# A change to a kernel

A Trainium2 kernel in raw Bass. Each change is traced through the code before it is run; then its result is given, and at the end why.

## The inputs

From the reference program:

~~~python
kernel_name = 'mk_decoder_postln_d1_seqx_r4_1db7b8'
~~~

The reference program's inputs, by name, type and shape:

~~~text
x: float32 [8, 512, 256]
ctx_1024: float32 [8, 512, 256]
L0_attn_Wq: float32 [256, 256]
L0_attn_Wkv: float32 [256, 512]
L0_attn_q_g: float32 [16]
L0_attn_q_b: float32 [16]
L0_attn_k_g: float32 [16]
L0_attn_k_b: float32 [16]
L0_attn_Wwin: float32 [256, 32]
L0_attn_bwin: float32 [32]
L0_attn_Wout: float32 [256, 256]
L0_ffn_router_w: float32 [8, 256]
L0_ffn_expert_w1: float32 [8, 1024, 256]
L0_ffn_expert_w2: float32 [8, 256, 1024]
~~~

## The kernel

This version passes the check below. Parts that the changes do not touch are left out, as marked.

~~~python
from contextlib import ExitStack
import concourse.bass as bass
from concourse import mybir
F32 = mybir.dt.float32
I32 = mybir.dt.int32
U32 = mybir.dt.uint32
BF16 = mybir.dt.bfloat16
F16 = mybir.dt.float16
ALU = mybir.AluOpType
ACT = mybir.ActivationFunctionType
AX = mybir.AxisListType
P = 128
B, L, E = 8, 512, 256
# ... lines 14 to 18 left out
CHUNK = T // P
# ... lines 20 to 49 left out
AT_IDENT = 0
# ... lines 51 to 89 left out
def past(t, k):
    return not isinstance(t, int) or t >= k
def group(ap, g):
    return ap[:, g * GROUP:(g + 1) * GROUP]
def row(ap, t):
    return ap[:, bass.ds(t, 1)]
def decoder_layer(nc, x, x_steps, ctx, ctx_t, Wq, Wkv, q_g, q_b, k_g, k_b, Wwin, bwin, Wout,
                  router_t, w1_t, w2_t, shape_consts, out):
    stack = ExitStack()
    with stack:
# ... lines 100 to 130 left out
        ident = consts[:, AT_IDENT:AT_IDENT + P]
# ... lines 132 to 195 left out
        w1_scale, w2_scale, up_scale, hid_scale, y_scale1, y_scale2 = (w_scale[:, k:k + 1] for k in range(6))
        w_exp = carve(mid, scale_at + 8, 2).bitcast(I32)
        assert scale_at + 10 <= 2 * K * E
        gate_col = next_low("experts", 4, 1)
        rows = next_low("experts", 4, E)
        rows_hi = next_low("experts", 2, E // 2).bitcast(F16)
        rows_lo = next_low("experts", 2, E // 2).bitcast(F16)
        hid = next_low("experts", 2, F)
        hid_hi = next_low("experts", 2, F // 2).bitcast(F16)
        hid_lo = next_low("experts", 2, F // 2).bitcast(F16)
        y_side = next_low("experts", 2, E)
        y_rows = next_low("experts", 4, E)
        assert low_used["experts"] <= LOW - EW // 2
        sum3 = next_low("end", 4, QT, E)
        out_rows = next_low("end", 2, QT, E)
        stats3 = next_low("end", 2, QT, 6)
        mean3 = next_low("end", 4, QT)
        rstd3 = next_low("end", 4, QT)
        q_all = carve(big, 0, CHUNK, E)
        k_all = carve(big, CHUNK * E, ROWS, E)
        v_all = carve(big, (CHUNK + ROWS) * E, ROWS, E)
        qk_prod = mid[:, 0:K * E]
        av_prod = [carve(mid, K * E, W0, E), carve(mid, (K + W0) * E, K - W0, E)]
        av_last = [carve(mid, 0, W0, E), carve(mid, W0 * E, K - W0, E)]
        x_step = carve(mid, 0, 2, X_QUAD, C, P)
        act_qk = carve(mid, K * E, 2, 2 * E)
        cen_qk = carve(mid, (K + 4) * E, 2, 2 * E)
        sq_qk = carve(mid, (K + 8) * E, 2, 2 * E)
        head_r = carve(mid, (K + 12) * E, GROUP, 2 * H)
        gate = next_low("window", CHUNK, H, R + 1)
        gains = next_low("window", 2, D)
        win_bias = next_low("window", 2 * H)
        query_rstd = next_low("window", 2, GROUP, H)
        w_out = next_low("window", C, E)
        biases = next_low("window", 2, D)
        sharp = next_low("window", CHUNK // 2, H)
        res_sum = next_low("window", CHUNK)
        neg_mean = next_low("window", CHUNK)
        res_spread = next_low("window", CHUNK)
        mean1 = next_low("window", CHUNK)
        rstd1 = next_low("window", CHUNK)
        score = next_low("window", 2, K * H)
        prob = next_low("window", 2, K * H)
        peak = next_low("window", 2, H)
        total = next_low("window", 2, H)
        inv_total = next_low("window", 2, H)
        win = carve(low, low_used["window"], CHUNK, 2 * H)
        w_piece = next_low("window", 2, PIECE)
        w_squares = next_low("window", 2, PIECES)
        w_sum = next_low("window", 2)
        w_in = carve(low, low_used["window"], C, QKVW)
        mixed_t = next_low("window", 2, C, P)
        tanh_y = next_low("window", 2, E)
        x_res = next_low("window", 2, E)
        y_sb = next_low("window", 2, E)
        psum = stack.enter_context(nc.psum_tensor("psum", [P, 8, 512], F32))
        q_psum = psum[:, 2:4, 0:E]
# ... lines 253 to 258 stand in the diff
        head_var = [psum[:, 6 - j % 2, 0:GROUP * 2 * H].rearrange("p (n x) -> p n x", x=2 * H) for j in range(GROUPS)]
        head_root = [psum[:, 6 - j % 2, 256:256 + GROUP * 2 * H].rearrange("p (n x) -> p n x", x=2 * H) for j in range(GROUPS)]
        key_rstd = psum[:, 6, K * H + H:K * H + H + GROUP * H].rearrange("p (n h) -> p n h", h=H)
        win_sig = psum[:, 7, 0:CHUNK // 2 * 2 * H].rearrange("p (n x) -> p n x", x=2 * H)
        count_psum = psum[:, 4, 0:P]
        count_beside = sem("count_beside")
        weights_loaded = sem("weights_loaded")
        fills_made = sem("fills_made")
        halo_zeroed = sem("halo_zeroed")
        w_in_loaded = sem("w_in_loaded")
        gains_loaded = sem("gains_loaded")
        x_first_loaded = sem("x_first_loaded")
        win_biased = sem("win_biased")
        win_silu = sem("win_silu")
        win_bias_beside = sem("win_bias_beside")
        gate_arg_made = sem("gate_arg_made")
        x_step_loaded = [sem("x_step_loaded0"), sem("x_step_loaded1")]
        qkv_done = sem("qkv_done")
        silu_done = sem("silu_done")
        centred = sem("centred")
        squared = sem("squared")
        var_done = sem("var_done")
        halo_loaded = sem("halo_loaded")
        sig_done = sem("sig_done")
        gained = sem("gained")
        var_eps = sem("var_eps")
        root_done = sem("root_done")
        gate_done = sem("gate_done")
        rstd_heads = sem("rstd_heads")
        q_scaled = sem("q_scaled")
        newton_step = sem("newton_step")
        k_scaled = sem("k_scaled")
        k_ready = sem("k_ready")
        q_ready = sem("q_ready")
        width_done = sem("width_done")
        gate_arg = sem("gate_arg")
        score_ready = sem("score_ready")
        exp_done = sem("exp_done")
        inv_ready = sem("inv_ready")
        av_ready = sem("av_ready")
        av_used = sem("av_used")
        mixed_copied = sem("mixed_copied")
        y_done = sem("y_done")
        tanh_done = sem("tanh_done")
        x1_last = sem("x1_last")
        norm1_shift = sem("norm1_shift")
        norm1_step = sem("norm1_step")
        last_prob = sem("last_prob")
        last_av_ready = sem("last_av_ready")
        y_parts = sem("y_parts")
        x_res_loaded = [sem("x_res_loaded0"), sem("x_res_loaded1")]
        res_mean_made = sem("res_mean_made")
        res_squared = sem("res_squared")
        res_kept = sem("res_kept")
        moment_step = sem("moment_step")
        mean_added = sem("mean_added")
        var_made = sem("var_made")
        rstd_ready = sem("rstd_ready")
# ... lines 317 to 320 left out
        silu_y_made = sem("silu_y_made")
        res_summed = sem("res_summed")
# ... lines 323 to 395 left out
        x1_loaded = [sem("x1_loaded0"), sem("x1_loaded1")]
        ctx_loaded = [sem("ctx_loaded0"), sem("ctx_loaded1")]
        out_stored = [sem("out_stored0"), sem("out_stored1")]
        rows_loaded = [sem("rows_loaded0"), sem("rows_loaded1"), sem("rows_loaded2"), sem("rows_loaded3")]
        x2_stored = [sem("x2_stored0"), sem("x2_stored1")]
        y_loaded = [sem(f"y_loaded{v}") for v in range(4)]
        y_added = sem("y_added")
        block = stack.enter_context(nc.Block())
        @block.sync
        def _(sp):
            for c in range(C):
                for w, a in ((Wq, 0), (Wkv, E), (Wwin, 3 * E)):
                    sp.dma_start(w_in[:, c, a:a + w.shape[1]], w[c * P:(c + 1) * P, :]).then_inc(w_in_loaded, 16)
                if c == 0:
                    sp.dma_start(x_step[:, 0, 0:1], x_steps[ORDER[0]:ORDER[0] + 1].rearrange("a (c q) p -> q a c p", q=P)
                                 ).then_inc(x_first_loaded, 16)
            def load_x_steps(m):
                first = 1 if m == 0 else 0
                if m >= 2:
                    sp.wait_ge(qkv_done, X_QUAD * (m - 1))
                t = ORDER[X_QUAD * m]
                sp.dma_start(x_step[:, m % 2, first:X_QUAD].rearrange("q a c p -> q (a c) p"),
                             x_steps[t + first:t + X_QUAD].rearrange("a (c q) p -> q (a c) p", q=P)
                             ).then_inc(x_step_loaded[m % 2], 16)
            load_x_steps(0)
            for m, (g, b) in enumerate(((q_g, q_b), (k_g, k_b))):
                sp.dma_start(gains[:, m, :], g.partition_broadcast(P)).then_inc(gains_loaded, 16)
                sp.dma_start(biases[:, m, :], b.partition_broadcast(P)).then_inc(gains_loaded, 16)
            sp.dma_start(win_bias, bwin.partition_broadcast(P)).then_inc(gains_loaded, 16)
            load_x_steps(1)
            sp.dma_start(consts[:, :], shape_consts).then_inc(weights_loaded, 16)
            for c in range(C):
                sp.dma_start(w_out[:, c, :], Wout[c * P:(c + 1) * P, :]).then_inc(weights_loaded, 16)
            sp.dma_start(router_w[:, :, :], router_t.rearrange("(c p) n -> p c n", p=P)).then_inc(weights_loaded, 16)
            for m in range(2, 6):
                load_x_steps(m)
            def load_halos(kv):
                for left in (True, False):
                    if kv is k_all:
                        sp.wait_ge(k_ready, K_PIECES * (1 if left else 2))
                    for b in range(B):
                        a, z = b * PER, (b + 1) * PER
                        if left:
                            sp.dma_start(kv[a + 1:z, 0:R, :], kv[a:z - 1, CHUNK:CHUNK + R, :]).then_inc(halo_loaded, 16)
                        else:
                            sp.dma_start(kv[a:z - 1, R + CHUNK:ROWS, :], kv[a + 1:z, R:2 * R, :]).then_inc(halo_loaded, 16)
            sp.wait_ge(halo_zeroed, 4)
            sp.wait_ge(silu_done, 2 * GROUP)
            load_halos(v_all)
            for m in range(6, CHUNK // X_QUAD):
                load_x_steps(m)
            load_halos(k_all)
            sp.wait_ge(sig_done, 2)
            def load_x_res(t, u, i):
                if past(t, 1):
                    sp.wait_ge(w_squared, 2 * t)
                for k, w in enumerate((w1_t, w2_t)):
# ... lines 453 to 459 stand in the diff
                if a < PARTS[3][0]:
                    sp.wait_ge(x1_ready, z)
                else:
                    sp.wait_ge(x1_last, z - PARTS[3][0])
                sp.dma_start(x1_chunk[:, a:z, :], q_all[:, a:z, :]).then_inc(x1_stored, 16)
            def load_sequence(b, u, i):
                if past(b, 2):
                    sp.wait_ge(sum2_done, QT * (b - 1))
                rows_of = "a (t p) e -> p (a t) e"
                if past(b, 2):
                    sp.wait_ge(x2t_done, b - 1)
                    sp.wait_ge(x2_ready, QT * (b - 1))
                else:
                    sp.wait_ge(x1_stored, 16 * len(PARTS))
                sp.dma_start(x1_n[:, u], x1_seq[bass.ds(b, 1)].rearrange(rows_of, p=P)).then_inc(x1_loaded[u], 16)
                sp.dma_start(ctx_ts[:, u], ctx_t[bass.ds(b, 1)].rearrange("a (c p) l -> p (a c) l", p=P)).then_inc(ctx_loaded[u], 16)
                sp.dma_start(ctx_sb[:, u], ctx[bass.ds(b, 1)].rearrange(rows_of, p=P)).then_inc(ctx_loaded[u], 16)
                for k, (w, x) in enumerate(((w1_t, F), (w2_t, E))):
                    sp.dma_start(w_f32[:, bass.ds(b, 1), k, :].rearrange("p a (r x) -> p (a r) x", x=x),
                                 w[bass.ds(b, 1)].rearrange("a (r p) x -> p (a r) x", p=P)).then_inc(w_loaded, 16)
                if past(b, 1):
                    store_x2(b - 1, 1 - u)
            def store_x2(b, u):
                sp.wait_ge(x2_ready, QT * (b + 1))
                sp.dma_start(x2_seq[bass.ds(b, 1)].rearrange("a (t p) e -> p (a t) e", p=P),
                             x2[:, bass.ds(QT * b, QT), :]).then_inc(x2_stored[u], 16)
            steps(sp, B, load_sequence)
            store_x2(B - 1, 1)
            for u in (0, 1):
                sp.wait_ge(x2_stored[u], 16 * (B // 2))
            sp.dma_start(sum_dram[0:T, :].rearrange("(p s) e -> p (s e)", p=P),
                         x2_dram.rearrange("(p s) e -> p (s e)", p=P)).then_inc(f_tables_stored, 16)
            sp.dma_start(sum_dram[T:T + P, :], x2_dram[0:P, :]).then_inc(f_tables_stored, 16)
            sp.wait_ge(gates_copied, 1)
            sp.dma_start(gate_dram.rearrange("(j p) a -> j (p a)", p=P),
                         gates_t[0:TOP * TILES, :]).then_inc(f_tables_stored, 16)
            def load_sums(g, v):
                if g >= 4:
                    sp.wait_ge(out_ready, QT * (g - 3))
                sp.dma_start(sum3[:, v], sum_group[g].rearrange("(p t) e -> p t e", p=P)).then_inc(y_loaded[v], 16)
            sp.wait_ge(y_added, 16 * SLOTS)
            for g in range(TILES // QT):
                load_sums(g, g % 4)
            for u in (0, 1):
                sp.wait_ge(out_stored[u], 16 * (TILES // QT // 2))
        @block.tensor
        def _(pe):
            pe.wait_ge(w_in_loaded, 16 * 3 * C)
            def project(n, u):
                quad, at = n // X_QUAD, n % X_QUAD
                if n == 0:
                    pe.wait_ge(x_first_loaded, 16)
                elif n == 1 or at == 0:
                    pe.wait_ge(x_step_loaded[quad % 2], 16 * (quad // 2 + 1))
                if n >= 2:
                    pe.wait_ge(silu_done, n - 1)
                for c in range(C):
                    nc.tensor.matmul(psum[:, u, :], x_step[:, quad % 2, at, c, :], w_in[:, c, 0:512],
                                     start=(c == 0), stop=(c == C - 1))
                for c in range(C):
                    last = nc.tensor.matmul(psum[:, 2 + u, 0:QKVW - 512], x_step[:, quad % 2, at, c, :], w_in[:, c, 512:QKVW],
                                            start=(c == 0), stop=(c == C - 1))
                last.then_inc(qkv_done, 1)
            for n in range(CHUNK):
                project(n, n % 2)
            pe.wait_ge(silu_done, CHUNK)
            pe.wait_ge(weights_loaded, 16 * (2 + C))
            pe.wait_ge(fills_made, 2)
            def mix(t, u, i, products=av_prod, ready=av_ready):
                if past(t, 2):
                    pe.wait_ge(mixed_copied, t - 1)
                for half, (a, n) in enumerate(((0, W0), (W0, K - W0))):
                    pe.wait_ge(ready, 2 * t + half + 1 if ready is av_ready else half + 1)
                    for w in range(n):
                        for c in range(C):
                            last = nc.tensor.matmul(psum[:, u, c * P:(c + 1) * P], products[half][:, w, c * P:(c + 1) * P],
                                                    ident, start=(a + w == 0 and c == 0),
                                                    stop=(a + w == K - 1 and c == C - 1), skip_group_check=True)
                    last.then_inc(av_used, 1)
# ... lines 539 to 551 stand in the diff
            def transpose_x1(u, c):
                for t in range(QT):
                    last = nc.tensor.transpose(psum[:, 4 + c, t * P:(t + 1) * P], x1_n[:, u, t, c * P:(c + 1) * P], ident)
                last.then_inc(x1t_done, 1)
            def attend(b, u, i, more=True):
                pe.wait_ge(ctx_loaded[u], 32 * i + 32)
                pe.wait_ge(tok_copied, 2 * b + 2)
                for t in range(QT):
                    if past(b, 1):
                        pe.wait_ge(exp2_done, QT * b - QT + t + 1)
                    for c in range(C):
                        last = nc.tensor.matmul(psum[:, t, 0:(t + 1) * P], x1_t[:, c, t * P:(t + 1) * P],
                                                ctx_ts[:, u, c, 0:(t + 1) * P], start=(c == 0), stop=(c == C - 1))
                    last.then_inc(s_done, 1)
                    if t == QT - 2 and past(b, 1):
                        transpose_x2(b - 1, 1 - u)
                if past(b, 1):
                    route(b - 1)
                for t in range(QT + 1):
                    if t < QT:
                        pe.wait_ge(exp2_done, QT * b + t + 1)
                        if t >= 2:
                            pe.wait_ge(pt_copied, QT * b + t - 1)
                        elif past(b, 1):
                            pe.wait_ge(pt_copied, QT * b + t - 1)
                        for k in range(t + 1):
                            last = nc.tensor.transpose(psum[:, 4 + t % 2, k * P:(k + 1) * P],
                                                       probs[:, t % 2, k * P:(k + 1) * P], ident)
                        last.then_inc(pt_done, 1)
                    if t:
                        q = t - 1
                        pe.wait_ge(pt_copied, QT * b + q + 1)
                        if q >= 2:
                            pe.wait_ge(sum2_done, QT * b + q - 1)
                        elif past(b, 1):
                            pe.wait_ge(logits_copied, b)
                        for k in range(q + 1):
                            last = nc.tensor.matmul(psum[:, 6 + q % 2, 0:E], probs_t[:, q % 2, k, :], ctx_sb[:, u, k, :],
                                                    start=(k == 0), stop=(k == q))
                        last.then_inc(av_done, 1)
                        if more and q == QT - 2:
                            pe.wait_ge(x1_loaded[1 - u], 16 * (i + u) + 16)
                            transpose_x1(1 - u, 0)
                        if more and q == QT - 1:
                            transpose_x1(1 - u, 1)
            def transpose_x2(b, b_u):
                pe.wait_ge(normed2, QT * (b + 1))
                for c in range(C):
                    for t in range(QT):
                        last = nc.tensor.transpose(psum[:, 6 + c, t * P:(t + 1) * P],
                                                   x1_n[:, b_u, t, c * P:(c + 1) * P], ident)
                last.then_inc(x2t_done, 1)
            def route(b):
                pe.wait_ge(x2t_copied, b + 1)
                for t in range(QT):
                    for c in range(C):
                        last = nc.tensor.matmul(psum[:, 7, t * N_EXP:(t + 1) * N_EXP], x2_t[:, c, t * P:(t + 1) * P],
# ... lines 609 to 633 left out
            nc.tensor.transpose(psum[0:TOP * TILES, 3, 0:P], top_v.rearrange("p k t -> p (k t)"), ident).then_inc(gates_turned, 1)
# ... lines 635 to 638 left out
            def transpose_rows(s, v, i):
                pe.wait_ge(rows_loaded[v], 16 * i + 16)
                for c in range(C):
                    last = nc.tensor.transpose(psum[:, v % 2, c * P:(c + 1) * P], rows[:, v, c * P:(c + 1) * P], ident)
# ... lines 643 to 650 left out
            def down(u, e, j):
                both = w_parts[:, bass.ds(e, 1), 2:4, j * E:(j + 1) * E].rearrange("p a k n -> p (a k) n")
                high = w_parts[:, bass.ds(e, 1), 2:3, j * E:(j + 1) * E].rearrange("p a k n -> p (a k) n")
                nc.tensor.matmul(psum[:, 6 + u, :], hid_hi[:, u, j * P:(j + 1) * P], both, start=(j == 0), stop=False,
                                 skip_group_check=True)
                return nc.tensor.matmul(psum[:, 6 + u, E:2 * E], hid_lo[:, u, j * P:(j + 1) * P], high, start=False,
                                        stop=(j == FB - 1), skip_group_check=True)
# ... lines 658 to 693 left out
        def _(act):
# ... lines 695 to 699 left out
            def silu(n, u):
# ... lines 701 to 705 left out
                nc.scalar.activation(win[:, n, :], psum[:, 2 + u, E:E + 2 * H], ACT.Copy).then_inc(silu_done, 1)
# ... lines 707 to 711 left out
            def win_silus(k):
                act.wait_ge(win_biased, k + 1)
                nc.scalar.activation(win[:, half_of(k), :], win[:, half_of(k), :], ACT.Silu).then_inc(win_silu, 1)
            def win_sigmoids(k):
                act.wait_ge(win_silu, k + 1)
                nc.scalar.activation(win_sig, win[:, half_of(k), :], ACT.Sigmoid).then_inc(sig_done, 1)
            def gates(k):
                act.wait_ge(gate_arg, k + 1)
                nc.scalar.activation(gate[:, half_of(k)], gate[:, half_of(k)], ACT.Sigmoid).then_inc(gate_done, 1)
            for n in range(CHUNK):
                silu(n, n % 2)
                if n:
                    square(n - 1, (n - 1) % 2)
                if n % GROUP == 1 and n > GROUP:
                    head_roots(n // GROUP - 1)
                if n == 2 * GROUP + 2:
                    win_silus(0)
                if n == 2 * GROUP + 4:
                    win_sigmoids(0)
            def mixed_out(t, u):
                act.wait_ge(av_used, 2 * t + 2)
                if past(t, 2):
                    act.wait_ge(y_done, t - 1)
                nc.scalar.activation(mixed_t[:, u], psum[:, u:u + 1, 0:C * P].rearrange("p a (c n) -> p (a c) n", n=P),
                                     ACT.Copy).then_inc(mixed_copied, 1)
                act.wait_ge(y_done, t + 1)
                if past(t, 2):
                    act.wait_ge(res_summed, t - 1)
                nc.scalar.activation(tanh_y[:, u, :], psum[:, 4 + u, 0:E], ACT.Tanh, scale=0.5).then_inc(tanh_done, 1)
                nc.scalar.activation(y_sb[:, u, :], psum[:, 4 + u, 0:E], ACT.Copy)
                act.wait_ge(tanh_done, t + 1)
                nc.scalar.activation(tanh_y[:, u, :], tanh_y[:, u, :], ACT.Copy, scale=0.5, bias=0.5).then_inc(y_parts, 1)
            def copy_queries(t, u):
                if past(t, 2):
                    act.wait_ge(qk_multiplied, t - 1)
                if isinstance(t, int) and t % GROUP == 0:
                    act.wait_ge(q_ready, 2 * order_of_group(t // GROUP) + 2)
                nc.scalar.activation(q_psum[:, u:u + 1, :], row(q_all, t), ACT.Copy).then_inc(q_beside, 1)
            def window(t, u, i, more=True):
                act.wait_ge(score_ready, t + 1)
                nc.scalar.activation(score[:, u, :], score[:, u, :], ACT.Exp, scale=SCALE).then_inc(exp_done, 1)
                if more:
                    copy_queries(t + 2, u)
                if past(t, 2):
                    mixed_out(t - 2, u)
                if past(t, 3):
                    keep(t - 3, 1 - u)
                if past(t, 4):
                    take_mean(t - 4)
                if past(t, LAG):
                    norm1(t - LAG)
                if past(t, 4):
                    take_spread(t - 4)
                square_weights(t, u, i)
            def square_weights(t, u, i):
                act.wait_ge(w_piece_loaded, 32 * t + 32)
                for k in range(2):
                    nc.scalar.activation(w_piece[:, k, :], w_piece[:, k, :], ACT.Square,
# ... lines 770 to 776 stand in the diff
                nc.scalar.activation(neg_mean[:, bass.ds(t, 1)], res_sum[:, bass.ds(t, 1)], ACT.Copy,
                                     scale=-1.0 / E).then_inc(res_mean_made, 1)
            def take_spread(t):
                act.wait_ge(res_mean_made, t + 1)
                if past(t, 1):
                    act.wait_ge(res_squared, t)
                nc.scalar.activation(squares_beside, q_all[:, bass.ds(t, 1), :].rearrange("p a e -> p (a e)"), ACT.Square,
                                     bias=neg_mean[:, bass.ds(t, 1)],
                                     accum_out=res_spread[:, bass.ds(t, 1)]).then_inc(res_squared, 1)
            def norm1(t):
                if not isinstance(t, int) or t % GROUP == 0:
                    act.wait_ge(norm1_shift, t // GROUP + 1)
                nc.scalar.activation(row(q_all, t), row(q_all, t), ACT.Identity, bias=mean1[:, bass.ds(t, 1)],
                                     scale=rstd1[:, bass.ds(t, 1)]).then_inc(x1_ready, 1)
            act.wait_ge(silu_done, CHUNK)
            act.wait_ge(q_ready, 2 * order_of_group(0) + 2)
            for t in range(2):
                copy_queries(t, t)
            square(CHUNK - 1, 1)
            win_silus(1)
            gates(0)
            win_sigmoids(1)
            head_roots(GROUPS - 1)
            gates(1)
            steps(act, LAG, window, LAG)
            steps(act, CHUNK - 2, window, LAG, LAG)
            for t in range(CHUNK - 2, CHUNK):
                window(t, t % 2, t // 2, more=False)
            for t in range(CHUNK - LAG, PARTS[2][1]):
                norm1(t)
            keep(CHUNK - 3, 1)
            take_mean(CHUNK - 4)
            mixed_out(CHUNK - 2, 0)
            take_spread(CHUNK - 4)
            take_mean(CHUNK - 3)
            take_spread(CHUNK - 3)
            mixed_out(CHUNK - 1, 1)
            keep(CHUNK - 2, 0)
            take_mean(CHUNK - 2)
            take_spread(CHUNK - 2)
            keep(CHUNK - 1, 1)
            take_mean(CHUNK - 1)
            take_spread(CHUNK - 1)
            def copy_x1t(b):
                for c in range(C):
                    act.wait_ge(x1t_done, 2 * b + c + 1)
                    if past(b, 2):
                        act.wait_ge(router_done, b - 1)
                    nc.scalar.activation(x1_t[:, c, :], psum[:, 4 + c, :], ACT.Copy).then_inc(tok_copied, 1)
            def attend(b, u, i, more=True):
                if past(b, 2):
                    high_part(b - 2, 1)
                def exp(t):
                    act.wait_ge(peak_ready, 2 * b + t // (QT // 2) + 1)
                    if t >= 2:
                        act.wait_ge(pt_done, QT * b + t - 1)
                    elif past(b, 1):
                        act.wait_ge(pt_done, QT * b + t - 1)
                    nc.scalar.activation(probs[:, t % 2, 0:(t + 1) * P], psum[:, t, 0:(t + 1) * P], ACT.Exp,
                                         bias=bias2[:, u, t:t + 1], scale=1.0 / E ** 0.5,
                                         accum_out=row_sum[:, u, t:t + 1]).then_inc(exp2_done, 1)
                def copy(t):
                    act.wait_ge(pt_done, QT * b + t + 1)
                    if t < 2 and past(b, 1):
                        act.wait_ge(router_done, b)
                    if t >= 2:
                        act.wait_ge(av_done, QT * b + t - 1)
                    elif past(b, 1):
                        act.wait_ge(av_done, QT * b + t - 1)
                    nc.scalar.activation(probs_t[:, t % 2, 0:t + 1, :], psum[:, 4 + t % 2, 0:(t + 1) * P].rearrange(
                        "p (k n) -> p k n", n=P), ACT.Copy).then_inc(pt_copied, 1)
                if past(b, 1):
                    keep_x2(b - 1, 1 - u)
                    x2_transposed(b - 1)
                exp(0)
                exp(1)
                if past(b, 1):
                    high_part(b - 1, 0)
                copy(0)
                exp(2)
                copy(1)
                exp(3)
                copy(2)
                copy(3)
                if more:
                    copy_x1t(b + 1)
            def high_part(e, k):
                act.wait_ge(w_scaled, 1)
                act.wait_ge(w_loaded, 32 * e + 32)
                if k or past(e, 1):
                    act.wait_ge(w_low_made, 2 * e + k)
                nc.scalar.activation(w_high[:, bass.ds(e, 1), k, 0:EW], w_f32[:, bass.ds(e, 1), k, :],
                                     ACT.Copy, scale=w_scale[:, k:k + 1]).then_inc(w_high_made, 1)
            def keep_x2(b, u):
                act.wait_ge(normed2, QT * (b + 1))
                nc.scalar.activation(x2[:, bass.ds(QT * b, QT), :], x1_n[:, u], ACT.Copy).then_inc(x2_ready, QT)
            def x2_transposed(b):
                act.wait_ge(x2t_done, b + 1)
                nc.scalar.activation(x2_t[:, :, :], psum[:, 6:8, :], ACT.Copy).then_inc(x2t_copied, 1)
# ... lines 876 to 885 left out
            nc.scalar.activation(count_psum, consts[:, AT_COUNT:AT_COUNT + P], ACT.Copy).then_inc(count_beside, 1)
            act.wait_ge(gap_made, 1)
            nc.scalar.activation(top_v[:, 1, :], top_v[:, 1, :], ACT.Exp).then_inc(gap_exp, 1)
            def lot(s, v, i):
                u = v % 2
                act.wait_ge(rows_t_done, s + 1)
                nc.scalar.activation(rows_hi[:, u, :], psum[:, u, 0:E], ACT.Copy, scale=2.0 ** X_BITS).then_inc(rows_high, 1)
# ... lines 893 to 910 left out
            for i in range(TOP * TILES // PART):
                act.wait_ge(slot_tiles, i + 1)
                nc.scalar.activation(is_slot[:, i * PART:(i + 1) * PART, SLOTS:], is_slot[:, i * PART:(i + 1) * PART, SLOTS:],
                                     ACT.Copy, scale=consts[:, AT_ROW:AT_ROW + 1]).then_inc(slots_marked, 1)
            act.wait_ge(gates_turned, 1)
            nc.scalar.activation(gates_t[0:TOP * TILES, :], psum[0:TOP * TILES, 3, 0:P], ACT.Copy).then_inc(gates_copied, 1)
# ... lines 917 to 929 left out
                act.wait_ge(out_ready, QT * (g + 1))
                act.dma_start(out_group[g].rearrange("(p t) e -> p t e", p=P),
                              out_rows[:, u]).then_inc(out_stored[u], 16)
            for g in range(TILES // QT):
                norm3(g, g % 2, g % 4)
        @block.gpsimd
        def _(pool):
            def done(ins, signal, count):
                ins.then_inc(signal, 1)
                pool.wait_ge(signal, count)
            nc.gpsimd.memset(v_all[:, 0:R, :], 0.0).then_inc(halo_zeroed, 1)
            nc.gpsimd.memset(v_all[:, R + CHUNK:ROWS, :], 0.0).then_inc(halo_zeroed, 1)
            nc.gpsimd.memset(ones_pp[:, :], 1.0).then_inc(fills_made, 1)
            nc.gpsimd.memset(minus_half[:, :], -0.5).then_inc(fills_made, 1)
            pool.wait_ge(fills_made, 2)
            def gain_qk(n, u):
                pool.wait_ge(centred, n + 1)
                at, apart = ORDER[n] * E, (CHUNK + R) * E
                both = big[:, at:at + 2 * apart].rearrange("p (m x) -> p m x", x=apart)[:, :, 0:E]
                nc.gpsimd.tensor_tensor(both.rearrange("p m (h d) -> p m h d", d=D),
                                        cen_qk[:, u, :].rearrange("p (m h d) -> p m h d", m=2, d=D),
                                        gains.unsqueeze(2).to_broadcast([P, 2, H, D]), ALU.mult).then_inc(gained, 1)
            def queries_of(j, half):
                n = j * GROUP + half * GROUP // 2
                return q_all[:, ORDER[n]:ORDER[n] + GROUP // 2, :]
            def scale_queries(j, half):
                pool.wait_ge(gained, GROUP * (j + 1))
                pool.wait_ge(rstd_heads, j + 1)
                part = queries_of(j, half).rearrange("p s (h d) -> p s h d", d=D)
                rstd = query_rstd[:, j % 2, half * GROUP // 2:(half + 1) * GROUP // 2, :]
                nc.gpsimd.tensor_tensor(part, part, rstd.unsqueeze(3).to_broadcast([P, GROUP // 2, H, D]),
                                        ALU.mult).then_inc(q_scaled, 1)
            def shift_queries(j, half):
                pool.wait_ge(q_scaled, 2 * j + half + 1)
                part = queries_of(j, half).rearrange("p s (h d) -> p (s h) d", d=D)
                nc.gpsimd.tensor_tensor(part, part, biases[:, 0:1, :].to_broadcast([P, GROUP // 2 * H, D]),
                                        ALU.add).then_inc(q_ready, 1)
            pool.wait_ge(gains_loaded, 16 * 5)
            def finish_queries(n):
                j, at = (n - 4) // GROUP - 1, (n - 4) % GROUP
                if j >= 0 and at % 4 == 0:
                    scale_queries(j, at // 4)
                if j >= 0 and at % 4 == 2:
                    shift_queries(j, at // 4)
            for n in range(CHUNK):
                gain_qk(n, n % 2)
                finish_queries(n)
            def weigh_values(t, u):
                pool.wait_ge(inv_ready, t + 1)
                done(nc.gpsimd.tensor_tensor(prob[:, u, :].rearrange("p (h w) -> p h w", w=K),
                                             score[:, u, :].rearrange("p (h w) -> p h w", w=K),
                                             inv_total[:, u, :].unsqueeze(2).to_broadcast([P, H, K]), ALU.mult), prob_made, t + 1)
                for half, (a, n) in enumerate(((0, W0), (W0, K - W0))):
                    if past(t, 1):
                        pool.wait_ge(av_used, 2 * t + half - 1)
                    values = v_all[:, bass.ds(t + a, n), :].rearrange("p w (h d) -> p w h d", d=D)
                    weights = prob[:, u, :].rearrange("p (h w) -> p w h", w=K)[:, a:a + n, :].unsqueeze(3)
# ... lines 987 to 997 stand in the diff
                nc.gpsimd.tensor_tensor(scores, scores, peak[:, u, :].unsqueeze(2).to_broadcast([P, H, K]),
                                        ALU.subtract).then_inc(score_ready, 1)
                if isinstance(t, int) and t == 0:
                    for n in range(CHUNK, CHUNK + GROUP + 4):
                        finish_queries(n)
# ... lines 1003 to 1009 stand in the diff
            def norm_part(k):
                a, z = PARTS[k]
                pool.wait_ge(res_squared, z)
                rstd = rstd1[:, a:z]
                nc.gpsimd.tensor_scalar(rstd, res_spread[:, a:z], 1.0 / E, EPS, ALU.mult, ALU.add).then_inc(norm1_step, 1)
                pool.wait_ge(norm1_step, 2 * k + 1)
                nc.gpsimd.tensor_tensor(rstd, rstd, minus_half[:, 0:z - a], ALU.pow).then_inc(norm1_step, 1)
                pool.wait_ge(norm1_step, 2 * k + 2)
                nc.gpsimd.tensor_tensor(mean1[:, a:z], neg_mean[:, a:z], rstd, ALU.mult).then_inc(norm1_shift, 1)
            for k in range(3):
                steps(pool, PARTS[k][1] + 4, window, 6, PARTS[k - 1][1] + 4 if k else 0)
# ... lines 1021 to 1028 stand in the diff
            for i in range(TOP * TILES // PART):
                pool.wait_ge(slot_hits, i + 1)
                pairs = slice(i * PART, (i + 1) * PART)
                nc.gpsimd.tensor_tensor(is_slot[:, pairs, 0:SLOTS], is_slot[:, pairs, SLOTS:],
                                        consts[:, AT_TILE + i * PART:AT_TILE + (i + 1) * PART].unsqueeze(2)
                                        .to_broadcast([P, PART, SLOTS]), ALU.mult).then_inc(slot_tiles, 1)
            pool.wait_ge(routed, 1)
            for u in (0, 1):
                pool.wait_ge(x2_stored[u], 16 * (B // 2))
            def fetch_rows(s, v):
                if s >= 4:
                    pool.wait_ge(rows_t_done, s - 3)
                nc.gpsimd.indirect_dma_start(rows[:, v, :], None, x2_dram, bass.IndirectOffsetOnAxis(slot_src[:, s:s + 1], 0)
                                             ).then_inc(rows_loaded[v], 16)
            def fetch_gates(s, v):
                if s >= 4:
                    pool.wait_ge(y_copied, s - 3)
                else:
                    pool.wait_ge(f_tables_stored, 48)
                nc.gpsimd.indirect_dma_start(gate_col[:, v, :], None, gate_dram, bass.IndirectOffsetOnAxis(slot_pair[:, s:s + 1], 0)
                                             ).then_inc(gate_loaded[v], 16)
            def send(s, v):
                pool.wait_ge(y_copied, s + 1)
                if s:
                    pool.wait_ge(y_added, 16 * s)
                nc.gpsimd.indirect_dma_start(sum_dram, bass.IndirectOffsetOnAxis(slot_dst[:, s:s + 1], 0), y_rows[:, v, :], None,
                                             compute_op=ALU.add).then_inc(y_added, 16)
            for s in range(SLOTS + 8):
                if s < SLOTS:
                    fetch_rows(s, s % 4)
                if s >= 8:
                    send(s - 8, s % 4)
                if 4 <= s < SLOTS + 4:
                    fetch_gates(s - 4, s % 4)
            for g in range(TILES // QT):
                root(rstd3[:, g % 4, :], QT, B + g + 1)
        @block.vector
        def _(dve):
            def done(ins, signal, count):
                ins.then_inc(signal, 1)
                dve.wait_ge(signal, count)
            def moments(st, mean, var, count):
                done(nc.vector.tensor_tensor(mean, st[:, :, 1], st[:, :, 4], ALU.subtract), moment_step, 4 * count + 1)
                done(nc.vector.tensor_tensor(var, mean, mean, ALU.mult), moment_step, 4 * count + 2)
                nc.vector.tensor_tensor(mean, st[:, :, 1], st[:, :, 4], ALU.add).then_inc(mean_added, 1)
                done(nc.vector.tensor_scalar(var, var, 0.25, EPS, ALU.mult, ALU.add), moment_step, 4 * count + 3)
                done(nc.vector.scalar_tensor_tensor(var, st[:, :, 2], 1.0 / E, var, ALU.mult, ALU.add), moment_step, 4 * count + 4)
                dve.wait_ge(mean_added, count + 1)
                nc.vector.tensor_scalar(mean, mean, 0.5, None, ALU.mult)
                nc.vector.scalar_tensor_tensor(var, st[:, :, 5], 1.0 / E, var, ALU.mult, ALU.add).then_inc(var_made, 1)
            def variance(n, u):
                dve.wait_ge(squared, n + 1).then_inc(dve_waited, 1)
                nc.vector.tensor_reduce(head_var[n // GROUP][:, n % GROUP, :], sq_qk[:, u, :].rearrange("p (x d) -> p x d", d=D),
                                        op=ALU.add, axis=AX.X).then_inc(var_done, 1)
            def centre(n, u):
                dve.wait_ge(silu_done, n + 1)
                heads = act_qk[:, u, :].rearrange("p (x d) -> p x d", d=D)
                done(nc.vector.tensor_reduce(head_sum[:, u, :], heads, op=ALU.add, axis=AX.X), head_mean_summed, n + 1)
# ... lines 1087 to 1186 left out
            def window(t, u, i, gate_at):
# ... lines 1188 to 1207 left out
                gates = row(gate, t + gate_at).rearrange("p a h r -> p (a h) r")
# ... lines 1209 to 1244 left out
            def norm_rows(part):
                a, z = PARTS[part]
                dve.wait_ge(norm1_shift, part + 1)
                for t in range(a, z):
                    nc.vector.tensor_scalar(q_all[:, t, :], q_all[:, t, :], rstd1[:, t:t + 1], mean1[:, t:t + 1], ALU.mult,
# ... lines 1250 to 1504 left out
~~~

## The check

Each version is built for the chip and then run in the instruction-level simulator with its race detector on. The run must end, and the outputs must be finite and agree with the reference within bounds. A version can fail by a data race, a semaphore race, a deadlock, NaN or inf, wrong values, a read of memory that it has not written, or a refusal by the build. The simulator fills memory that was never written with NaN and refuses most reads of bytes that still belong to an earlier tile.

## Change 1, to the kernel above

~~~diff
--- before.py
+++ after.py
@@ -253,6 +253,7 @@
         raw = psum[:, 6, 0:K * H]
         last_inv = psum[:, 6, K * H:K * H + H]
         squares_beside = psum[:, 7, 0:E]
+        res_psum = psum[:, 4:6, E:2 * E]
         head_sum = psum[:, 4, 0:4 * H].rearrange("p (u x) -> p u x", u=2)
         bias_beside = psum[:, 4, 4 * H:6 * H]
         edge = psum[:, 4, 256:256 + CHUNK // 2 * H].rearrange("p (n h) -> p n h", h=H)
@@ -453,7 +454,7 @@
                     parts = w.rearrange("e r c -> (e r c)").rearrange("(n p x) -> n p x", p=P, x=PIECE)
                     sp.dma_start(w_piece[:, k, :], parts[bass.ds(t, 1)].rearrange("a p x -> p (a x)")).then_inc(w_piece_loaded, 16)
                 if past(t, 2):
-                    sp.wait_ge(res_kept, t - 1)
+                    sp.wait_ge(res_summed, t - 1)
                 sp.dma_start(x_res[:, u, :], x_chunk[:, bass.ds(t, 1), :].rearrange("p a e -> p (a e)")).then_inc(x_res_loaded[u], 16)
             steps(sp, CHUNK, load_x_res)
             for a, z in PARTS:
@@ -539,13 +540,23 @@
                 pe.wait_ge(mixed_copied, t + 1)
                 if past(t, 2):
                     pe.wait_ge(y_parts, t - 1)
+                    pe.wait_ge(res_kept, t - 1)
                 for c in range(C):
                     last = nc.tensor.matmul(psum[:, 4 + u, 0:E], mixed_t[:, u, c, :], w_out[:, c, :],
                                             start=(c == 0), stop=(c == C - 1))
                 last.then_inc(y_done, 1)
+                if past(t, 1):
+                    add_x(t - 1, 1 - u, i if u else i - 1)
+            def add_x(t, u, i):
+                pe.wait_ge(x_res_loaded[u], 16 * i + 16)
+                pe.wait_ge(silu_y_made, t + 1)
+                nc.tensor.matmul(res_psum[:, u, :], ident, x_res[:, u, :], start=True, stop=False, skip_group_check=True)
+                nc.tensor.matmul(res_psum[:, u, :], ident, tanh_y[:, u, :], start=False, stop=True,
+                                 skip_group_check=True).then_inc(res_summed, 1)
             steps(pe, CHUNK - 2, mix, 4)
             mix(CHUNK - 2, 0, CHUNK // 2 - 1)
             mix(CHUNK - 1, 1, CHUNK // 2 - 1, av_last, last_av_ready)
+            add_x(CHUNK - 1, 1, CHUNK // 2 - 1)
             pe.wait_ge(y_parts, CHUNK)
             pe.wait_ge(w_summed, 1)
             nc.tensor.matmul(psum[:, 0, 0:2], ones_pp[:, :], w_sum[:, :], start=True, stop=True).then_inc(w_total, 1)
@@ -770,7 +781,7 @@
                                          accum_out=w_squares[:, k, bass.ds(t, 1)]).then_inc(w_squared, 1)
             def keep(t, u):
                 act.wait_ge(res_summed, t + 1)
-                nc.scalar.activation(row(q_all, t), x_res[:, u:u + 1, :], ACT.Copy,
+                nc.scalar.activation(row(q_all, t), res_psum[:, u:u + 1, :], ACT.Copy,
                                      accum_out=res_sum[:, bass.ds(t, 1)]).then_inc(res_kept, 1)
             def take_mean(t):
                 act.wait_ge(res_kept, t + 1)
@@ -987,11 +998,9 @@
                     weights = weights.to_broadcast([P, n, H, D])
                     nc.gpsimd.tensor_tensor(av_prod[half][:, :, :].rearrange("p w (h d) -> p w h d", d=D),
                                             values, weights, ALU.mult).then_inc(av_ready, 1)
-            def silu_add_x(t, u, i):
+            def silu_y(t, u):
                 pool.wait_ge(y_parts, t + 1)
-                done(nc.gpsimd.tensor_tensor(tanh_y[:, u, :], tanh_y[:, u, :], y_sb[:, u, :], ALU.mult), silu_y_made, t + 1)
-                pool.wait_ge(x_res_loaded[u], 16 * i + 16)
-                nc.gpsimd.tensor_tensor(x_res[:, u, :], x_res[:, u, :], tanh_y[:, u, :], ALU.add).then_inc(res_summed, 1)
+                nc.gpsimd.tensor_tensor(tanh_y[:, u, :], tanh_y[:, u, :], y_sb[:, u, :], ALU.mult).then_inc(silu_y_made, 1)
             def window(t, u, i):
                 pool.wait_ge(peak_found, t + 1)
                 scores = score[:, u, :].rearrange("p (h w) -> p h w", w=K)
@@ -1003,7 +1012,7 @@
                 if past(t, 1):
                     weigh_values(t - 1, 1 - u)
                 if past(t, 2):
-                    silu_add_x(t - 2, u, i - 1)
+                    silu_y(t - 2, u)
             def root(var, n, count):
                 pool.wait_ge(var_made, count)
                 nc.gpsimd.tensor_tensor(var, var, minus_half[:, 0:n], ALU.pow).then_inc(rstd_ready, 1)
@@ -1021,8 +1030,8 @@
                 norm_part(k)
             steps(pool, CHUNK, window, 6, PARTS[2][1] + 4)
             norm_part(3)
-            silu_add_x(CHUNK - 2, 0, CHUNK // 2 - 1)
-            silu_add_x(CHUNK - 1, 1, CHUNK // 2 - 1)
+            silu_y(CHUNK - 2, 0)
+            silu_y(CHUNK - 1, 1)
             norm_part(4)
             for b in range(B):
                 root(rstd2[:, b % 2, :], QT, b + 1)
~~~

### Trace

1. The diff, hunk by hunk.
 - 253: adds `res_psum = psum[:, 4:6, E:2 * E]`, which is columns 256 to 511 of banks 4 and 5.
 - 453: SP's wait before loading `x_res[:, u, :]` becomes `res_summed >= t - 1`; it was `res_kept`.
 - 539: PE's `mix` gains a wait on `res_kept`, then calls `add_x(t - 1, ...)` after the y matmuls. `add_x` waits `x_res_loaded[u]` and `silu_y_made`, runs two matmuls into `res_psum[:, u, :]` and increments `res_summed`. One `add_x(CHUNK - 1, ...)` follows the last `mix`.
 - 770: ACT's `keep` reads `res_psum` where it read `x_res`.
 - 987: Pool's `silu_add_x` becomes `silu_y`. The add into `x_res`, its load wait and Pool's own wait are removed; only the product increments `silu_y_made`.
 - 1003 and 1021: the calls are renamed.

2. Shapes and legality of `add_x`. `ident` is `[P, P]`, and `x_res[:, u, :]` and `tanh_y[:, u, :]` are `[P, 256]` in SBUF. The output is 256 fp32 columns, half of one bank. The Trainium skill's page on PSUM says that one matmul output must fit in one 2 KiB bank, and this one does. `ident` comes from `consts`, covered by `pe.wait_ge(weights_loaded, 16 * (2 + C))`. The operands are legal.

3. Does `start=True` in bank `4 + u` destroy the y result beside it? The same page says that `first_mm` clears the written-bits of the whole bank and leaves the data. The y group for that t has already stopped, and `add_x(t)` waits `silu_y_made >= t + 1`, so ACT has read y before `y_parts` reached t + 1. Nothing is left to accumulate there. In the other direction, y(t + 2) opens the bank after `pe.wait_ge(res_kept, t - 1)`, which for the trip t + 2 means that `keep(t)` has read the residual. No conflict here.

4. Can ACT and PE collide on a bank in a middle trip, say t = 10? PE writes y(10) to bank 4, then `add_x(9)` to bank 5. ACT may then read bank 4 for the tanh of 10. Its earlier reads of bank 5 (tanh and y copy of 9) finished before `y_parts` reached 10, which Pool needed for `silu_y_made` = 10. `keep(9)` reads bank 5 after `res_summed` = 10. The next write of bank 5 is y(11), behind `res_kept >= 10`. The bank accesses are ordered.

5. SBUF reuse. `x_res[u]` for t is reloaded after `res_summed >= t - 1`, so `add_x(t - 2)`, its last reader now, is done. `tanh_y[u]` and `y_sb[u]` are rewritten in `mixed_out(t)` after `act.wait_ge(res_summed, t - 1)`. That count implies `add_x(t - 2)`, hence also `silu_y(t - 2)`. The removed Pool load wait moved to PE with the right counts: at t = 2, u = 0, i = 1 the call is `add_x(1, 1, 0)` and waits 16; at t = 3 it is `add_x(2, 0, 1)` and waits 32.

6. Does the steady loop make progress? In ACT's `window(10)` the order is `mixed_out(8)`, then `keep(7)`. `keep(7)` waits `res_summed >= 8`, meaning `add_x(7)`, which PE issues in `mix(8)` after y(8).
 - y(8) needs `mixed_copied >= 9`, given by the first half of `mixed_out(8)`, which stands before `keep(7)`.
 - y(8) also needs `res_kept >= 7`, that is `keep(6)`, from `window(9)`.
 - `silu_y_made >= 8` comes from `silu_y(7)` in Pool's `window(9)`, after `y_parts` reached 8 in ACT's `window(9)`.
 - SP's load of t = 7 waits `res_summed >= 6`, given earlier, in `mix(6)`.
 The loop works because `mixed_out(t - 2)` precedes `keep(t - 3)`.

7. First trips. `mix(0)` has `past(0, 1)` false, so there is no `add_x(-1)`. `mix(1)` calls `add_x(0, 0, 0)`, which waits `x_res_loaded[0] >= 16` and `silu_y_made >= 1`. `silu_y(0)` runs in Pool's `window(2)` and `mixed_out(0)` in ACT's `window(2)`. ACT's first `keep` is in `window(3)`, after `mixed_out(1)`. These counts are consistent.

8. The last trips, with `CHUNK` written as N. `T` is in a part left out, so the indices stay symbolic; `B * L / P` would give 32. ACT's last `window(N - 1, ..., more=False)` runs `mixed_out(N - 3)` and then `keep(N - 4)`. After the norm1 loop the tail, not altered by the diff, is:
 `keep(CHUNK - 3, 1)`
 `take_mean(CHUNK - 4)`
 `mixed_out(CHUNK - 2, 0)`
 Here the order is reversed: `keep(N - 3)` comes before `mixed_out(N - 2)`. Question: who gives `keep(N - 3)` its `res_summed >= N - 2`?

9. Counting `res_summed`. `mix(1)` to `mix(N - 3)` issue `add_x(0)` to `add_x(N - 4)`, that is N - 3 increments. The increment to N - 2 is `add_x(N - 3)`, issued only inside `mix(CHUNK - 2, 0, CHUNK // 2 - 1)`, behind its `pe.wait_ge(mixed_copied, t + 1)` with t = N - 2, so behind `mixed_copied >= N - 1`.

10. Counting `mixed_copied`. `mixed_out(0)` to `mixed_out(N - 3)` give N - 2. The next increment is in `mixed_out(CHUNK - 2, 0)` on ACT, behind `keep(CHUNK - 3, 1)` in the same instruction stream. The Trainium skill's page on TensorE calls the ACT queue strict FIFO, and `act.wait_ge(res_summed, t + 1)` holds ACT's own sequence, so `mixed_out(N - 2)` cannot pass it.

11. Could another increment free either side? In the printed lines `res_summed` is now incremented only in `add_x`, and `mixed_copied` only in `mixed_out`. PE executes its waits in program order, so `add_x(N - 3)` cannot overtake `mix(N - 2)`'s wait. In the version before, Pool's `silu_add_x(CHUNK - 3)`, run in its `window(CHUNK - 1)`, gave `res_summed` without y(N - 2), so the reversed tail was harmless there. With N = 32, ACT waits for `res_summed` 30 holding 29, while PE waits for `mixed_copied` 31 holding 30.

12. The other tail places, briefly. `keep(CHUNK - 2, 0)` stands after `mixed_out(CHUNK - 1, 1)`, so it would be served by `add_x(N - 2)` in the last `mix`. `keep(CHUNK - 1, 1)` would be served by the extra `add_x(CHUNK - 1, ...)`. Only the pair `keep(N - 3)` and `mixed_out(N - 2)` is crossed. `PARTS` is in a part left out, so whether `norm_part(3)` also waits inside the cycle is open and not needed.

13. Weighing. The bank sharing, the buffer reuse and the load counts all close. The crossed waits at the tail form a two-engine cycle, ACT on `res_summed` and PE on `mixed_copied`, on every schedule and independent of timing. The forecast is a run that stops in the attention tail with instructions waiting on each other for ever.

Verdict before the run: it deadlocks (chance of passing: 3 in 100).

### Result

The version deadlocked.

~~~text
DeadlockException: Deadlock detected!
simulate(): machine quiescent with 26 timeline(s) still parked — deadlock:
  core 0 I-10561: parked on SemWait { wait: SyncWait { sync_type: semaphore, id: 160, ant_name: Some("res_summed"), wait_mode: sem_ge_reg, wait_value: None, wait_reg: Some("SP_tmp_131") }, receive_overhead_ns: 0 }
  core 0 I-6231: parked on SemWait { wait: SyncWait { sync_type: semaphore, id: 160, ant_name: Some("res_summed"), wait_mode: sem_ge_imm, wait_value: Some(30), wait_reg: None }, receive_overhead_ns: 8 }
  core 0 I-7404: parked on SemWait { wait: SyncWait { sync_type: semaphore, id: 149, ant_name: Some("res_squared"), wait_mode: sem_ge_imm, wait_value: Some(30), wait_reg: None }, receive_overhead_ns: 35 }
[cut]
~~~

## Trying a fix

Steps 8 to 11 found it: I-6231's wait for `res_summed` 30 is `keep(CHUNK - 3, 1)`, with N = 32. I-7404's `res_squared` 30, likely `norm_part(3)`, follows from it. The message is cut. Moving `mixed_out(CHUNK - 2, 0)` first supplies `mixed_copied` 31.

~~~diff
--- before.py
+++ after.py
@@ -816,7 +816,7 @@
             for t in range(CHUNK - LAG, PARTS[2][1]):
                 norm1(t)
+            mixed_out(CHUNK - 2, 0)
             keep(CHUNK - 3, 1)
             take_mean(CHUNK - 4)
-            mixed_out(CHUNK - 2, 0)
             take_spread(CHUNK - 4)
             take_mean(CHUNK - 3)
~~~

`mixed_out(30)` needs `res_summed` 29, already held, and y(30) needs `res_kept` 29 from the last window. `add_x(29)` then frees `keep(29)`, whose `take_spread` gives `res_squared` 30 before Pool reaches `silu_y(30)`. y(31) needs `res_kept` 30, which `keep(29)` gives before `mixed_out(31)`. Remaining risk: left-out users of bank 4, whose `edge` shares columns with `res_psum`, and a race hidden by the deadlock. A pass is likely. Chance of passing: 86 in 100.

The patched version passed the check.

The pass confirms that this order ends the run with accepted outputs in the simulator; the patched version was not run on a chip. The patch cures the fault and keeps the change whole. It changes only ACT's order: `keep(CHUNK - 3, 1)` and `take_mean(CHUNK - 4)` now stand behind `mixed_out(CHUNK - 2, 0)` in ACT's stream. The `norm_part(3)` reading rests on the left-out `PARTS`.

## Why change 1 failed

The deciding rule comes from the code: each engine's stream meets its waits in order, so a wait cannot be served by an increment that depends on a later instruction of the same stream. Before the change, Pool's `silu_add_x` raised `res_summed` for t = 29 in its `window(31)` with no need of y(30). A chip would hang too, since both waits are unsatisfiable; the Trainium skill's page on debugging hangs names unsatisfiable semaphore waits as a cause (not run).

The trace in hindsight. Steps 8 to 11 decided it, and their counts hold on a recount. Step 8 kept `CHUNK` symbolic because `T` is left out; the message's 30 agrees with 32. Step 12 left open whether `norm_part(3)` waits inside the cycle. The `res_squared` wait at 30 is likely that one; it is served by `take_spread(29)`, so it is a victim of the cycle, and the patched version passes with `norm_part(3)` unchanged. No second fault showed in the run.

To carry over. When an increment moves to an engine whose stream first waits on the old waiter, recheck the hand-written tail as well as the steady loop: here each `keep` had to follow the `mixed_out` that lets PE reach its `add_x`.
